# Set-up reworked to normalise the first batch from the resident residual tile and to load biases in four transfers, with the row-maximum units and PE fill work re-spaced inside each step

A Trainium2 kernel in raw Bass, reviewed for correctness before it was run.

## The reference

~~~python
import numpy as np
import jax
import jax.numpy as jnp
def _softmax(x, axis=-1):
    return jax.nn.softmax(x, axis=axis)
def _gelu(x):
    return jax.nn.gelu(x, approximate=True)
def _silu(x):
    return jax.nn.silu(x)
def _sigmoid(x):
    return jax.nn.sigmoid(x)
def _layernorm(x, axis=-1, eps=1e-5):
    m = jnp.mean(x, axis=axis, keepdims=True)
    v = jnp.var(x, axis=axis, keepdims=True)
    return (x - m) / jnp.sqrt(v + eps)
def _scatter_add(tgt, idx, src, axis=0):
    return tgt.at[idx].add(src)
def _segment_sum(src, seg, n):
    return jax.ops.segment_sum(src, seg, n)
kernel_name = 'mk_conv_seq_d1_conv_nchw512_d5b107'
def setup_inputs(seed: int = 0):
    np.random.seed(seed)
    _w = jnp.asarray
    def _rec_inputs():
        import jax
        import jax.numpy as jnp
        _gk = jax.random.key(seed)
        x = 7.22e-05 + 1 * jax.random.normal(jax.random.fold_in(_gk, 1), (16, 512, 32, 32), jnp.float32)
        return x
    x = _rec_inputs()
    def _L0_conv_setup():
        import jax, jax.numpy as jnp
        import numpy as np
        NUM_HEADS = 8
        NUM_GROUPS = 32
        EPS = 1e-05
        def group_norm(x, scale, bias):
            b, c, t = x.shape
            xg = x.reshape(b, NUM_GROUPS, c // NUM_GROUPS, t)
            mean = xg.mean(axis=(2, 3), keepdims=True)
            var = xg.var(axis=(2, 3), keepdims=True)
            xn = ((xg - mean) * jax.lax.rsqrt(var + EPS)).reshape(b, c, t)
            return xn * scale[None, :, None] + bias[None, :, None]
        key = jax.random.key(seed)
        ks = jax.random.split(key, 3)
        b, c, h, w = (16, 512, 32, 32)
        x = jax.random.normal(ks[0], (b, c, h, w), dtype=jnp.float32)
        gn_scale = jnp.ones((c,), jnp.float32)
        gn_bias = jnp.zeros((c,), jnp.float32)
        w_qkv = jax.random.normal(ks[1], (3 * c, c), jnp.float32) * c ** (-0.5)
        b_qkv = jnp.zeros((3 * c,), jnp.float32)
        w_proj = jax.random.normal(ks[2], (c, c), jnp.float32) * c ** (-0.5)
        b_proj = jnp.zeros((c,), jnp.float32)
        return {'x': x, 'gn_scale': gn_scale, 'gn_bias': gn_bias, 'w_qkv': w_qkv, 'b_qkv': b_qkv, 'w_proj': w_proj, 'b_proj': b_proj}
    _L0_conv_all = _L0_conv_setup()
    _L0_conv_in = {k: v for k, v in _L0_conv_all.items() if k in ('gn_scale', 'gn_bias', 'w_qkv', 'b_qkv', 'w_proj', 'b_proj', )}
    del _L0_conv_all
    return {
        "x": x,
        "L0_conv_gn_scale": _L0_conv_in["gn_scale"],
        "L0_conv_gn_bias": _L0_conv_in["gn_bias"],
        "L0_conv_w_qkv": _L0_conv_in["w_qkv"],
        "L0_conv_b_qkv": _L0_conv_in["b_qkv"],
        "L0_conv_w_proj": _L0_conv_in["w_proj"],
        "L0_conv_b_proj": _L0_conv_in["b_proj"],
    }
def reference(x, L0_conv_gn_scale, L0_conv_gn_bias, L0_conv_w_qkv, L0_conv_b_qkv, L0_conv_w_proj, L0_conv_b_proj):
    import jax
    import jax.numpy as jnp
    def _L0_conv_ref(x, gn_scale, gn_bias, w_qkv, b_qkv, w_proj, b_proj):
        import jax, jax.numpy as jnp
        import numpy as np
        NUM_HEADS = 8
        NUM_GROUPS = 32
        EPS = 1e-05
        def group_norm(x, scale, bias):
            b, c, t = x.shape
            xg = x.reshape(b, NUM_GROUPS, c // NUM_GROUPS, t)
            mean = xg.mean(axis=(2, 3), keepdims=True)
            var = xg.var(axis=(2, 3), keepdims=True)
            xn = ((xg - mean) * jax.lax.rsqrt(var + EPS)).reshape(b, c, t)
            return xn * scale[None, :, None] + bias[None, :, None]
        b, c, h, w = x.shape
        t = h * w
        xf = x.reshape(b, c, t)
        xn = group_norm(xf, gn_scale, gn_bias)
        qkv = jnp.einsum('oc,bct->bot', w_qkv, xn) + b_qkv[None, :, None]
        dh = c // NUM_HEADS
        qkv = qkv.reshape(b * NUM_HEADS, 3 * dh, t)
        q, k, v = jnp.split(qkv, 3, axis=1)
        scale = dh ** (-0.25)
        logits = jnp.einsum('bct,bcs->bts', q * scale, k * scale)
        weight = jax.nn.softmax(logits.astype(jnp.float32), axis=-1).astype(logits.dtype)
        attn = jnp.einsum('bts,bcs->bct', weight, v)
        attn = attn.reshape(b, c, t)
        out = jnp.einsum('oc,bct->bot', w_proj, attn) + b_proj[None, :, None]
        return (xf + out).reshape(b, c, h, w)
    def _gn(v, G=32, eps=1e-5):
        B_, C_, H_, W_ = v.shape
        g = v.reshape(B_, G, C_ // G, H_, W_)
        m = jnp.mean(g, axis=(2, 3, 4), keepdims=True)
        s = jnp.var(g, axis=(2, 3, 4), keepdims=True)
        return ((g - m) / jnp.sqrt(s + eps)).reshape(v.shape)
    def _ln_c(v, eps=1e-6):
        m = jnp.mean(v, axis=1, keepdims=True)
        s = jnp.var(v, axis=1, keepdims=True)
        return (v - m) / jnp.sqrt(s + eps)
    def _ln_t(v, eps=1e-5):
        m = jnp.mean(v, axis=-1, keepdims=True)
        s = jnp.var(v, axis=-1, keepdims=True)
        return (v - m) / jnp.sqrt(s + eps)
    def _to_tokens(v):
        B_, C_, H_, W_ = v.shape
        return v.reshape(B_, C_, H_ * W_).transpose(0, 2, 1)
    def _from_tokens(t, like):
        B_, C_, H_, W_ = like.shape
        return t.transpose(0, 2, 1).reshape(B_, C_, H_, W_)
    x = _L0_conv_ref(x, L0_conv_gn_scale, L0_conv_gn_bias, L0_conv_w_qkv, L0_conv_b_qkv, L0_conv_w_proj, L0_conv_b_proj)
    return x
_drawn_inputs = setup_inputs
def setup_inputs(seed=0):
    import zlib
    import numpy as np
    out = dict(_drawn_inputs(seed))
    spreads = {'L0_conv_gn_scale': (1.0, 0.545),
     'L0_conv_gn_bias': (0.0, 0.1),
     'L0_conv_b_qkv': (0.0, 0.1),
     'L0_conv_b_proj': (0.0, 0.1)}
    factors = {}
    for name, (base, spread) in spreads.items():
        noise = np.random.default_rng([zlib.crc32(name.encode()), seed]).standard_normal(out[name].shape)
        drawn = base * np.exp(spread * noise) if base else spread * noise
        out[name] = jnp.asarray(drawn.astype(out[name].dtype))
    for name, factor in factors.items():
        out[name] = (out[name] * factor).astype(out[name].dtype)
    return out
~~~

## The kernel before

This version passed the check below.

Parts that the change does not touch are left out, as marked.

~~~python
from contextlib import ExitStack
import concourse.bass as bass
from concourse import mybir
F32 = mybir.dt.float32
F32R = mybir.dt.float32r
F16 = mybir.dt.float16
ALU = mybir.AluOpType
ACT = mybir.ActivationFunctionType
AX = mybir.AxisListType
B, C, T = 16, 512, 1024
HEADS, DH = 8, 64
GROUPS, EPS = 32, 1e-5
P = 128
KT = C // P
PAIRS = HEADS // 2
ITERS = B * PAIRS
NS = T // P
HALF = 512
QK_SCALE = float(DH) ** -0.25
XN_MAX = 128.0
V_RANGE = 32768.0
P_SHIFT = 4 * 0.6931471805599453
VW = 2 * DH + 2
OT_BANK = 3
PL_ON_DVE = (5,)
MAX_EARLY = [(tt, 0) for tt in range(NS // 2)]
MAX_ORDER = MAX_EARLY + [(tt, u) for tt in range(NS) for u in (0, 1) if (tt, u) not in MAX_EARLY]
def slots_of(i_static, x, tail, prep, xprep):
    y = 1 - x
    row_maxima = iter([("max", y, tt, u) for tt, u in MAX_ORDER] if prep else [])
    def maxima(n):
        return [u for _, u in zip(range(n), row_maxima)]
    if x == 0:
        slots = [
            [("mean",)] * xprep + [("qk", y, 0)],
            [("qk", y, 1)] + [("var",)] * xprep + maxima(2),
            maxima(3),
            maxima(2) + [("ot", 0)] * tail + maxima(1),
            maxima(2) + [("ot", 1)] * tail + maxima(1),
            maxima(3) + [("proj", 0)] * tail,
            maxima(2) + [("proj", 1)] * tail,
            [("m", y)] + [("proj", 2)] * tail + [("vt", 1)] + [("proj", 3)] * tail,
        ]
    else:
        slots = [
            [("qk", y, 0)] * prep + [("proj", 4)] * tail,
            [("qk", y, 1)] * prep + [("proj", 5)] * tail,
            [("proj", 6)] * tail + maxima(2),
            maxima(2) + [("v", 0)] * prep + maxima(1),
            maxima(2) + [("v", 1)] * prep + maxima(1),
            maxima(4) + [("vt", 0)] * prep,
            maxima(4) + [("proj", 7)] * tail,
            [("m", y)] * prep,
        ]
    return slots
class Part:
    def __init__(self, base, first, last, tail, prep, xprep, steps=(0, 1)):
        self.base, self.first, self.last = base, first, last
        self.tail, self.prep, self.xprep, self.steps = tail, prep, xprep, steps
        self.slots = {}
        self.index = {}
        for x in steps:
            s = slots_of(None, x, tail, prep if x == 1 else True, xprep)
            self.slots[x] = s
            for slot in s:
                for u in slot:
                    self.index[u, x] = len(self.index)
        self.per = len(self.index)
        n = last - first + 1
# ... lines 70 to 88 left out
def attention_block(nc, x_in, gn_scale, gn_bias, w_qkv, b_qkv, w_proj, b_proj,
                    ident_in, group_in, mask_in, out, w_dram):
    ctx = ExitStack()
    def sb(name, shape, dt=F32):
        return ctx.enter_context(nc.sbuf_tensor(name, shape, dt))
    def sem(name):
        return ctx.enter_context(nc.semaphore(name))
    with ctx:
# ... lines 97 to 140 left out
        logits = ctx.enter_context(nc.psum_tensor("logits", [P, T], F32))
        o_ps = ctx.enter_context(nc.psum_tensor("o_ps", [P, 3 * HALF], F32))
        fill = [ctx.enter_context(nc.psum_tensor(f"fill{k}", [P, HALF], F32)) for k in range(3)]
# ... lines 144 to 179 left out
        y_done = sem("y_done")
        xn_hi = sem("xn_hi")
        xn_lo = sem("xn_lo")
        raw = [p_f[:, k * HALF:(k + 1) * HALF] for k in range(2)]
        gamma = p_f[:, 2 * HALF:3 * HALF]
        beta = p_f[:, 3 * HALF:4 * HALF]
        scaled = [p_f[:, (4 + k) * HALF:(5 + k) * HALF] for k in range(2)]
        waste = p_f[:, 6 * HALF:7 * HALF]
        wt_f = p_f[:, 7 * HALF:8 * HALF]
        st_h = [at_h[:, k * HALF:(k + 1) * HALF] for k in range(2)]
        st_l = [at_l[:, k * HALF:(k + 1) * HALF] for k in range(2)]
        NQK, NV, NP = HEADS, PAIRS, KT
        NW = NQK + NV + NP
        def w_rows(n):
            if n < NQK:
                r = n * 3 * DH
                return [(w_qkv[r:r + P, :], b_qkv[r:r + P], 0, P)]
            if n < NQK + NV:
                return [(w_qkv[r:r + DH, :], b_qkv[r:r + DH], x * DH, DH)
                        for x in range(2) for r in [(2 * (n - NQK) + x) * 3 * DH + 2 * DH]]
            r = (n - NQK - NV) * P
            return [(w_proj[r:r + P, :], b_proj[r:r + P], 0, P)]
        def w_loads(n):
            return len(w_rows(n))
        set_up = []
        for n in range(NW):
            set_up.append(("wt", n))
            if n >= NQK + NV:
                set_up.append(("pb", n - NQK - NV))
        first_x = len(set_up)
        for j in range(KT):
            set_up += [("mean", j), ("var", j)]
        number_of = {u: n for n, u in enumerate(set_up)}
        parts = parts_after(len(set_up))
        epilogue = parts[-1].end
        def for_parts(eng, body):
            for part in parts:
                if part.first == part.last:
                    body(part, part.first)
# ... lines 219 to 221 left out
        def wait(eng, s, value):
            if isinstance(value, int) and value <= 0:
                return
            eng.wait_ge(s, value)
        def o_tile(tt, a, b):
            at = (tt // OT_BANK) * HALF + (tt % OT_BANK) * VW
            return o_ps[:, at + a:at + b]
        def o_tiles(a, b):
            return o_ps[:, :].rearrange("p (g w) -> p g w", g=3)[:, :, 0:OT_BANK * VW] \
                .rearrange("p g (t w) -> p g t w", t=OT_BANK)[:, :, :, a:b]
        def nine(t):
            return t[:, :].rearrange("p (g t d) -> p g t d", g=3, t=OT_BANK)
        def v_cols(x, a, b):
            return v_t[x][:, :].rearrange("p (s w) -> p s w", s=NS)[:, :, a:b]
        def xn_at(t, batch, j, a, n):
            return t[:, bass.ds((batch % 2) * (KT * T) + j * T + a, n)]
        def wait_low(eng, n, s):
            k, s4 = (n, s - 4) if s >= 4 else (n - 1, s + 4)
            on_dve = s4 in PL_ON_DVE
            same = [t for t in range(NS) if (t in PL_ON_DVE) == on_dve]
            count = k * len(same) + same.index(s4) + 1
            wait(eng, pl_dve if on_dve else pl_pool, count)
        def wait_low_of(eng, n, s):
            on_dve = s in PL_ON_DVE
            same = [t for t in range(NS) if (t in PL_ON_DVE) == on_dve]
            eng.wait_ge(pl_dve if on_dve else pl_pool, n * len(same) + same.index(s) + 1)
        def wait_apart(eng, s, value):
            if isinstance(value, int):
                return wait(eng, s, value)
            value = eng.to_reg(value)
            eng.wait_ge(const_set, 6 + CONST_DVE)
            eng.wait_ge(s, value)
        block = ctx.enter_context(nc.Block())
        @block.sync
        def _(eng):
            eng.dma_start(ident[:, :], ident_in).then_inc(const_loaded, 16)
            eng.dma_start(group_mean[:, :], group_in).then_inc(const_loaded, 16)
            eng.dma_start(own_tile[:, :], mask_in).then_inc(const_loaded, 16)
            eng.dma_start(gamma, gn_scale.rearrange("(a n) -> a n", a=1).to_broadcast([P, C])).then_inc(const_loaded, 16)
            eng.dma_start(beta, gn_bias.rearrange("(a n) -> a n", a=1).to_broadcast([P, C])).then_inc(const_loaded, 16)
            for n in range(NW):
                for _, bias, p0, k in w_rows(n):
                    eng.dma_start(b_cols[p0:p0 + k, n:n + 1], bias.rearrange("(p a) -> p a", a=1))\
                        .then_inc(const_loaded, 16)
            for n in range(NW):
                if n >= 2:
                    eng.wait_ge(fill_ready, number_of["wt", n - 2] + 1)
                for src, _, p0, k in w_rows(n):
                    eng.dma_start(raw[n % 2][p0:p0 + k, :], src).then_inc(w_loaded[n % 2], 16)
                if n == 3:
                    for o in range(KT):
                        eng.dma_start(acc[:, o * T:(o + 1) * T], x_in[0, o * P:(o + 1) * P, :])\
                            .then_inc(acc_in, 16)
                    eng.dma_start(xs[:, :], x_in[0, 0:P, :]).then_inc(xs_in, 16)
            for j in range(1, KT):
                eng.wait_ge(xn_lo, j)
                eng.dma_start(xs[:, :], x_in[0, j * P:(j + 1) * P, :]).then_inc(xs_in, 16)
            for k in range(2):
                eng.wait_ge(w_stored[k], 16 * NW)
            eng.dma_start(w_qk[0][:, :].bitcast(F32), w_dram[0, :, 0, :]).then_inc(wqk_in[0], 16)
            eng.dma_start(w_v[:, :].bitcast(F32), w_dram[0, :, 2, :]).then_inc(wv_in, 16)
            def loads(part, i, closes=False, more_x=True):
                if i_max(part) < ITERS - 1:
                    wait(eng, qk_hi, 4 * (2 * i + 1) + 4)
                    eng.dma_start(w_qk[1][:, :].bitcast(F32), w_dram[(i + 1) % PAIRS, :, 1, :]).then_inc(wqk_in[1], 16)
                if more_x:
                    wait(eng, xn_lo, KT + i + 1)
                    k = i + 1
                    eng.dma_start(xs[:, :], x_in[k // PAIRS + 1, bass.ds((k % PAIRS) * P, P), :])\
                        .then_inc(xs_in, 16)
                if i_max(part) < ITERS - 2:
                    wait(eng, qk_hi, 4 * (2 * i + 2) + 4)
                    eng.dma_start(w_qk[0][:, :].bitcast(F32), w_dram[(i + 2) % PAIRS, :, 0, :]).then_inc(wqk_in[0], 16)
                    wait(eng, vt_hi, 2 * (i + 1) + 1)
                    eng.dma_start(w_v[:, :].bitcast(F32), w_dram[(i + 2) % PAIRS, :, 2, :]).then_inc(wv_in, 16)
                if part.first >= 0:
                    if part.tail:
                        wait(eng, fill_ready, part.number(i, ("proj", 2 * KT - 1), 1) + 1)
                    eng.dma_start(w_p[:, :].bitcast(F32), w_dram[i % PAIRS, :, 3, :]).then_inc(wp_in, 16)
                if closes:
                    finish_batch(part, i)
            def i_max(part):
                return part.last
            def finish_batch(part, i):
# ... lines 306 to 311 left out
                for o in range(KT):
                    eng.wait_ge(acc_out, 16 * KT * b)
                    eng.dma_start(acc[:, o * T:(o + 1) * T], x_in[b, o * P:(o + 1) * P, :])\
                        .then_inc(acc_in, 16)
            main = parts[2]
            for part in parts:
# ... lines 318 to 334 left out
        def _(eng):
            eng.memset(minus_half[:, :], -0.5).then_inc(const_set, 1)
            eng.memset(p_shift[:, :], P_SHIFT).then_inc(const_set, 1)
            eng.memset(one_row[:, :], 1.0).then_inc(const_set, 1)
            for x in range(2):
                eng.memset(v_t[x][:, :], 1.0).then_inc(const_set, 1)
            eng.memset(p_bias[:, :], 0.0).then_inc(const_set, 1)
            def inverse_std(n, number):
                eng.wait_ge(fill_free, number + 1)
                wait(eng, y_done, n)
                eng.tensor_tensor(rstd[:, :], var_eps[:, :], minus_half[:, :], ALU.pow)\
                    .then_inc(rstd_done, 1)
            def norm_tile(n, batch, j):
                eng.wait_ge(xn_hi, n + 1)
                eng.tensor_tensor(xn_at(xn_l, batch, j, 0, T), xs[:, :],
                                  xn_at(xn_h, batch, j, 0, T).bitcast(F32), ALU.subtract)\
                    .then_inc(xn_lo, 1)
            eng.wait_ge(const_set, 6 + CONST_DVE)
            for j in range(KT):
                inverse_std(j, number_of["var", j])
                norm_tile(j, 0, j)
            def low_parts(i, x, s):
                g = (2 * i + x) * NS + s
                eng.wait_ge(ph_done, g + 1)
                wait(eng, pv_done, g - 3)
                r = (s % 4) * T
                eng.tensor_tensor(p_l[:, r:r + T], p_f[:, r:r + T], p_h[:, r:r + T], ALU.subtract)\
                    .then_inc(pl_pool, 1)
            def body(part, i):
                if part.first < 0:
                    return
                for x in range(2):
                    for s in range(NS):
                        if x == 0 and s == 1 and part.xprep:
                            inverse_std(i + KT, part.number(i, ("var",), 0))
                        if s not in PL_ON_DVE:
                            low_parts(i, x, s)
                        if x == 0 and s == 4 and part.xprep:
                            norm_tile(i + KT, i // PAIRS + 1, i % PAIRS)
            for_parts(eng, body)
        @block.scalar
        def _(eng):
            eng.wait_ge(const_set, 6 + CONST_DVE)
            for n in range(NW):
                u = number_of["wt", n]
                eng.wait_ge(fill_ready, u + 1)
                if n >= 2:
                    eng.wait_ge(w_stored[n % 2], 32 * (n // 2))
                ps = fill[u % 3]
                if n < NQK:
                    eng.activation(st_h[n % 2], ps[:, :], ACT.Copy, scale=QK_SCALE).then_inc(wt_hi, 1)
                elif n < NQK + NV:
                    eng.activation(st_h[n % 2], ps[:, :], ACT.Copy).then_inc(wt_hi, 1)
                else:
                    o = n - NQK - NV
                    if o == 0:
                        eng.wait_ge(w_steps, W_STEPS)
                    if o >= 1:
                        eng.wait_ge(fill_ready, number_of["pb", o - 1] + 1)
                    eng.activation(wt_f, ps[:, :], ACT.Copy).then_inc(wt_raw, 1)
                    for k in range(KT):
                        a = eng.activation(st_h[n % 2][:, k * P:(k + 1) * P], ps[:, k * P:(k + 1) * P],
# ... lines 397 to 400 left out
                for part, st in enumerate((st_h, st_l)):
                    if n < NQK:
                        dst = w_dram[n // 2, :, n % 2, part * C:(part + 1) * C]
                        src = st[n % 2].bitcast(F32)
                    elif n < NQK + NV:
                        dst = w_dram[n - NQK, :, 2, part * C:(part + 1) * C]
                        src = st[n % 2].bitcast(F32)
                    else:
                        c = part * C + (n - NQK - NV) * P
                        dst = w_dram[:, :, 3, c:c + P].rearrange("k p c -> p k c")
                        src = st[n % 2].bitcast(F32).rearrange("p (k c) -> p k c", k=KT)
                    eng.dma_start(dst, src).then_inc(w_stored[n % 2], 16)
            def norm_tile(n, batch, j):
                wait_apart(eng, y_done, n + 1)
                eng.activation(xn_at(xn_h, batch, j, 0, T), xs[:, :], ACT.Copy).then_inc(xn_hi, 1)
            for j in range(KT):
                norm_tile(j, 0, j)
            def body(part, i):
                att = part.first >= 0
                for x in part.steps:
                    y = 1 - x
                    n = 2 * i + x
                    def high_parts(n, s):
                        g, r = n * NS + s, (s % 4) * T
                        eng.wait_ge(exp_done, g + 1)
                        wait(eng, pv_done, g - 3)
                        eng.activation(p_h[:, r:r + T], p_f[:, r:r + T], ACT.Copy).then_inc(ph_done, 1)
                    def second_k(half):
                        c = half * HALF
                        eng.wait_ge(qk_hi, 4 * (n + 1) + 2 * half + 2)
                        eng.activation(a_k[y][0:DH, c:c + HALF], a_k[y][DH:P, c:c + HALF].bitcast(F32),
                                       ACT.Copy).then_inc(k_copied, 1)
                    def of_unit(u):
                        ps = fill[part.bank(u, x)]
# ... lines 435 to 448 left out
                        elif u[0] == "ot":
                            c = u[1] * HALF
                            eng.activation(at_h[:, c:c + HALF], ps[:, :], ACT.Copy).then_inc(at_hi, 1)
                    for s in range(NS):
                        units = part.slots[x][s]
# ... lines 454 to 464 left out
                        if s == 1 and (att and not (x == 0 and part.first == 0)):
# ... lines 466 to 468 left out
                            eng.activation(nine(o_low), o_tiles(DH + 1, 2 * DH + 1), ACT.Copy)\
                                .then_inc(o_low_done, 1)
                        for u in units:
                            if u[0] in ("vt", "ot"):
                                of_unit(u)
                        if s == 1 and ("qk", y, 1) in units:
                            second_k(1)
                        if att:
                            high_parts(n, s)
                        if s == 2 and ("qk", y, 1) in part.slots[x][1]:
                            eng.wait_ge(qk_hi, 4 * (n + 1) + 4)
                            eng.dma_start(b_q[y][0:DH, :].bitcast(F32), a_q[y][0:DH, :].bitcast(F32))\
                                .then_inc(dup_q[y], 16)
                        if s == 0 and ("qk", y, 0) in units:
                            of_unit(("qk", y, 0))
                            second_k(0)
                        if x == 0 and s == 3 and part.xprep:
                            norm_tile(i + KT, i // PAIRS + 1, i % PAIRS)
            for_parts(eng, body)
            last = 2 * ITERS
            eng.wait_ge(pv_done, last * NS)
            eng.wait_ge(o_sum_done, last - 1)
            eng.wait_ge(r_done, last)
            eng.activation(nine(o_low), o_tiles(DH + 1, 2 * DH + 1), ACT.Copy).then_inc(o_low_done, 1)
            for h in range(2):
                u = epilogue + h
                eng.wait_ge(fill_ready, u + 1)
                eng.activation(at_h[:, h * HALF:(h + 1) * HALF], fill[u % 3][:, :], ACT.Copy)\
                    .then_inc(at_hi, 1)
        @block.vector
        def _(eng):
            eng.memset(o_ps[:, :], 1.0).then_inc(const_set, 1)
            eng.wait_ge(const_set, 6 + 1)
            for x in range(2):
                for u in range(2):
                    eng.tensor_copy(b_k[x][DH:DH + NS, u * HALF:(u + 1) * HALF], one_row[DH:DH + NS, :])\
                        .then_inc(const_set, 1)
            eng.wait_ge(const_loaded, 16 * (5 + NW + NV))
            count = 0
            def step(a):
                nonlocal count
                count += 1
                a.then_inc(w_steps, 1)
                eng.wait_ge(w_steps, count)
            seen = [0, 0]
            for n in range(NW):
                w = raw[n % 2]
                seen[n % 2] += 16 * w_loads(n)
                eng.wait_ge(w_loaded[n % 2], seen[n % 2])
                if n < NQK + NV:
                    if n >= 2:
                        eng.wait_ge(fill_ready, number_of["wt", n - 2] + 1)
                    step(eng.tensor_tensor_reduce(out=waste, in0=w, in1=beta, scale=1.0, scalar=0.0,
                                                  op0=ALU.mult, op1=ALU.add, accum_out=dots[:, n:n + 1]))
                    m = eng.tensor_tensor(scaled[n % 2], w, gamma, ALU.mult)
                    if n < NQK:
                        m.then_inc(w_scaled, 1)
                        step(eng.tensor_scalar(qk_bias[:, n:n + 1], dots[:, n:n + 1], b_cols[:, n:n + 1],
                                               QK_SCALE, ALU.add, ALU.mult))
                    else:
                        p = n - NQK
                        step(m)
                        step(eng.tensor_reduce(v_inv[:, p:p + 1], scaled[n % 2], AX.X, ALU.add,
# ... lines 532 to 550 left out
                else:
                    for k in range(KT):
                        a = eng.scalar_tensor_tensor(st_l[n % 2][:, k * P:(k + 1) * P],
                                                     ps[:, k * P:(k + 1) * P], v_inv[:, k:k + 1],
                                                     st_h[n % 2][:, k * P:(k + 1) * P].bitcast(F32),
                                                     ALU.mult, ALU.subtract)
                    a.then_inc(fill_free, 1)
                    o = n - NQK - NV
                    u = number_of["pb", o]
                    eng.wait_ge(fill_ready, u + 1)
                    eng.tensor_scalar(p_bias[:, o:o + 1], fill[u % 3][:, 0:1], b_cols[:, n:n + 1],
                                      None, ALU.add).then_inc(fill_free, 1)
            def stats(n):
                eng.wait_ge(xs_in, 16 * (n + 1))
                for h in range(2):
                    a = eng.bn_stats(bn[:, 6 * h:6 * h + 6], xs[:, h * HALF:(h + 1) * HALF])
                a.then_inc(bn_done, 1)
                wait_apart(eng, bn_done, 2 * n + 1)
                eng.bn_aggr(mv[:, :], bn[:, :]).then_inc(bn_done, 1)
            def mean_unit(n, number, bank):
                eng.wait_ge(fill_ready, number + 1)
                eng.tensor_copy(g_mean[:, :], fill[bank][:, 0:1]).then_inc(fill_free, 1)
                eng.wait_ge(fill_free, number + 1)
                eng.tensor_tensor(dev[:, :], mv[:, 0:1], g_mean[:, :], ALU.subtract).then_inc(x_steps, 1)
                eng.wait_ge(x_steps, 3 * n + 1)
                eng.tensor_tensor(var_in[:, :], dev[:, :], dev[:, :], ALU.mult).then_inc(x_steps, 1)
                eng.wait_ge(x_steps, 3 * n + 2)
                eng.tensor_tensor(var_in[:, :], var_in[:, :], mv[:, 1:2], ALU.add).then_inc(x_steps, 1)
            def var_unit(n, number, bank):
                eng.wait_ge(fill_ready, number + 1)
                eng.tensor_scalar(var_eps[:, :], fill[bank][:, 0:1], EPS, None, ALU.add)\
                    .then_inc(fill_free, 1)
            def normalise(n):
                eng.wait_ge(rstd_done, n + 1)
                eng.tensor_scalar(xs[:, :], xs[:, :], g_mean[:, 0:1], rstd[:, 0:1],
                                  ALU.subtract, ALU.mult).then_inc(y_done, 1)
            for j in range(KT):
                stats(j)
                mean_unit(j, number_of["mean", j], number_of["mean", j] % 3)
                var_unit(j, number_of["var", j], number_of["var", j] % 3)
                normalise(j)
            def low_parts(n, s):
                g = n * NS + s
                eng.wait_ge(ph_done, g + 1)
                wait(eng, pv_done, g - 3)
                r = (s % 4) * T
                eng.tensor_tensor(p_l[:, r:r + T], p_f[:, r:r + T], p_h[:, r:r + T], ALU.subtract)\
                    .then_inc(pl_dve, 1)
            def row_sums(n):
                eng.wait_ge(pv_done, (n + 1) * NS)
# ... lines 601 to 607 left out
            def normed(n, x):
# ... lines 609 to 612 left out
                rs = r_sum[:, 0:NS].rearrange("p (t a) -> p t a", a=1).to_broadcast([P, NS, DH])
                eng.tensor_tensor(dst, src, rs, ALU.mult).then_inc(o_n_done, 1)
            def attention_sum(u, number, bank, part, i, b):
                o, h = u[1] // 2, u[1] % 2
                eng.wait_ge(fill_ready, number + 1)
                if u[1] == 0:
                    eng.wait_ge(acc_in, 16 * KT * (b + 1))
                c = o * T + h * HALF
                p = (i - 1) % PAIRS
                eng.scalar_tensor_tensor(acc[:, c:c + HALF], fill[bank][:, :],
                                         p_bias[:, bass.ds(p * KT + o, 1)], acc[:, c:c + HALF],
                                         ALU.add, ALU.add).then_inc(fill_free, 1)
            def unit(part, i, x, u):
                n = 2 * i + x
                number, bank = part.number(i, u, x), part.bank(u, x)
# ... lines 628 to 642 left out
                elif u[0] == "max":
# ... lines 644 to 649 left out
                    if (tt, half) == MAX_ORDER[-1]:
                        eng.wait_ge(fill_free, number + 1)
                        eng.tensor_reduce(neg_max[:, :], row_max[:, :].rearrange("p (t h) -> p t h", h=2),
                                          AX.X, ALU.max, negate=True).then_inc(neg_done, 1)
                elif u[0] == "m":
                    h = u[1]
# ... lines 656 to 660 left out
                elif u[0] == "v":
                    eng.wait_ge(fill_ready, number + 1)
                    eng.tensor_copy(v_f[:, u[1] * HALF:(u[1] + 1) * HALF], ps[:, :]).then_inc(fill_free, 1)
                elif u[0] == "vt":
                    h = u[1]
# ... lines 666 to 669 left out
                elif u[0] == "ot":
                    c = u[1] * HALF
                    eng.wait_ge(at_hi, 2 * (i - 1) + u[1] + 1)
                    eng.tensor_tensor(at_l[:, c:c + HALF], ps[:, :], at_h[:, c:c + HALF].bitcast(F32),
                                      ALU.subtract).then_inc(fill_free, 1)
                elif u[0] == "proj":
                    attention_sum(u, number, bank, part, i, (i - 1) // PAIRS)
                elif u[0] == "mean":
                    mean_unit(i + KT, number, bank)
                elif u[0] == "var":
                    var_unit(i + KT, number, bank)
            def body(part, i):
                att = part.first >= 0
                for x in part.steps:
                    n = 2 * i + x
                    for s in range(NS):
                        prev = NS - 1 if s == 0 else s - 1
                        first_step = part.first == 0 and x == 0
                        if x == 0 and s == 0 and part.xprep:
                            stats(i + KT)
                        units = part.slots[x][s]
                        if units[:1] == [("m", 1 - x)]:
                            unit(part, i, x, units[0])
                            units = units[1:]
                        if att and prev in PL_ON_DVE and not (s == 0 and first_step):
                            low_parts(n - 1 if s == 0 else n, prev)
                        if s == 1 and ("qk", 1 - x, 1) in units:
                            unit(part, i, x, units[0])
                            units = units[1:]
                        if units[:1] == [("var",)]:
                            unit(part, i, x, units[0])
                            units = units[1:]
                        if s == 1 and att and not first_step:
                            row_sums(n - 1)
                            if units:
                                unit(part, i, x, units[0])
                                units = units[1:]
                            output(n - 1)
                        for u in units:
                            unit(part, i, x, u)
                        if s == 1 and att and not first_step:
                            normed(n - 1, 1 - x)
                        if x == 0 and s == 2 and part.xprep:
                            normalise(i + KT)
            for_parts(eng, body)
            last = 2 * ITERS
            if NS - 1 in PL_ON_DVE:
                low_parts(last - 1, NS - 1)
            row_sums(last - 1)
            output(last - 1)
            normed(last - 1, 1)
            for h in range(2):
                u = epilogue + h
                c = h * HALF
                eng.wait_ge(at_hi, 2 * (ITERS - 1) + h + 1)
                eng.tensor_tensor(at_l[:, c:c + HALF], fill[u % 3][:, :], at_h[:, c:c + HALF].bitcast(F32),
                                  ALU.subtract).then_inc(fill_free, 1)
            for k in range(2 * KT):
                u = epilogue + 2 + k
                attention_sum(("proj", k), u, u % 3, None, ITERS, B - 1)
        @block.tensor
        def _(eng):
            def bank_free(number):
                wait(eng, fill_free, number - 2)
            eng.wait_ge(const_loaded, 16 * (5 + NW + NV))
            eng.wait_ge(const_set, 6 + CONST_DVE)
            for n in range(NW):
                u = number_of["wt", n]
                bank_free(u)
                if n < NQK + NV:
                    eng.wait_ge(w_scaled, n + 1)
                    src = scaled[n % 2]
                else:
                    eng.wait_ge(w_loaded[n % 2], W_SEEN[n])
                    src = raw[n % 2]
                for k in range(KT):
                    a = eng.transpose(fill[u % 3][:, k * P:(k + 1) * P], src[:, k * P:(k + 1) * P],
                                      ident[:, :])
                a.then_inc(fill_ready, 1)
# ... lines 749 to 768 left out
            for j in range(KT):
                mean_unit(j, number_of["mean", j], number_of["mean", j] % 3)
                var_unit(j, number_of["var", j], number_of["var", j] % 3)
            def project(ps, w, batch, half, third):
                products = [(k, wp, xp) for k in range(KT) for wp, xp in ((0, xn_h), (0, xn_l), (1, xn_h))]
                n = len(products)
# ... lines 775 to 787 left out
            def turn_output(u, bank):
# ... lines 789 to 792 left out
                a.then_inc(fill_ready, 1)
            def unit(part, i, x, u):
                number, bank = part.number(i, u, x), part.bank(u, x)
                n = 2 * i + x
# ... lines 797 to 803 left out
                if after is not None:
                    due = max(due, part.index[after, x] + 1)
                (wait_apart if u[0] == "vt" else wait)(eng, fill_free, part.start(i) + due)
                if u[0] == "vt":
                    h = u[1]
# ... lines 809 to 831 left out
                elif u[0] == "proj":
                    if u[1] == 0:
                        eng.wait_ge(wp_in, 16 * i)
                    out_product(u, bank)
            def pieces_of(units):
                out = [(u, None) for u in units]
                for k, u in enumerate(units):
# ... lines 839 to 844 left out
            def piece(part, i, x, u, third):
# ... lines 846 to 853 left out
                if third == 0:
                    wait(eng, fill_free, part.start(i) + part.index[u, x] - 2)
                    if half == 0:
                        eng.wait_ge(loaded, 16 * (pair + 1))
                        if u[:2] == ("qk", 0):
                            eng.wait_ge(xn_lo, KT * (pair // PAIRS) + KT)
                a = project(ps, w, pair // PAIRS, half, third)
                if third == 2:
                    a.then_inc(fill_ready, 1)
            def scores(part, i, x, s):
# ... lines 864 to 878 left out
                a.then_inc(logits_ready, 1)
            def values(n, x, s, first, end):
                g = n * NS + s
                if first == 0:
# ... lines 883 to 895 left out
            def body(part, i):
                att = part.first >= 0
                for x in part.steps:
                    n = 2 * i + x
                    for s in range(NS):
                        units = pieces_of(part.slots[x][s])
                        if not att:
                            for u in units:
                                piece(part, i, x, *u)
                            continue
                        pn, px, ps = (n, x, s - 2) if s >= 2 else (n - 1, 1 - x, NS - 2 + s)
                        has_values = not (part.first == 0 and x == 0 and s < 2)
                        done = 0 if has_values else NS
                        if s == 0 and has_values:
                            values(pn, px, ps, 0, NS)
                            done = NS
                        if s == 1:
                            for u in [u for u in units if u[0][0] in ("qk", "var")]:
                                piece(part, i, x, *u)
                            units = [u for u in units if u[0][0] not in ("qk", "var")]
                        scores(part, i, x, s)
                        if s == 1 and has_values:
                            values(pn, px, ps, 0, NS)
                            done = NS
                        for k, u in enumerate(units):
                            piece(part, i, x, *u)
                            upto = (k + 1) * NS // len(units)
                            if upto > done and not (s == 2 and k == 0):
                                values(pn, px, ps, done, upto)
                                done = upto
                        if done < NS:
                            values(pn, px, ps, done, NS)
            for_parts(eng, body)
            last = 2 * ITERS
            values(last - 1, 1, NS - 2, 0, NS)
            values(last - 1, 1, NS - 1, 0, NS)
            eng.wait_ge(o_n_done, last)
            for h in range(2):
# ... lines 934 to 941 left out
CONST_DVE = 1 + 4
_LOADS = [1] * HEADS + [2] * PAIRS + [1] * KT
W_SEEN = [16 * sum(_LOADS[m] for m in range(n % 2, n + 1, 2)) for n in range(len(_LOADS))]
W_STEPS = 2 * HEADS + 6 * PAIRS - 0
def kernel(x, L0_conv_gn_scale, L0_conv_gn_bias, L0_conv_w_qkv, L0_conv_b_qkv, L0_conv_w_proj,
# ... lines 947 to 968 left out
    args = [nc.dram_tensor(k, a.shape, F32, kind="ExternalInput").ap() for k, a in arrays.items()]
    out = nc.dram_tensor("out", (B, C, T), F32, kind="ExternalOutput").ap()
    w_dram = nc.dram_tensor("w_dram", (PAIRS, P, 4, 2 * C), F32, kind="Internal").ap()
# ... lines 972 to 975 left out
~~~

## The change

The change shortens the set-up. The per-column bias loads become four strided DMAs, and the first batch's group norm reads `acc`, which already holds x, instead of reloading `xs` tile by tile. Normalised tiles alternate between `xs` and `v_f`, and the next tile's statistics run while the reciprocal deviation is pending. In the main loop the row-maximum units of the odd step are re-spaced. At s = 6 the vector engine frees one unit before its low part, and at s = 7 the tensor engine does five value tiles before the "m" unit.

~~~diff
--- before.py
+++ after.py
@@ -45,12 +45,12 @@
         slots = [
             [("qk", y, 0)] * prep + [("proj", 4)] * tail,
             [("qk", y, 1)] * prep + [("proj", 5)] * tail,
             [("proj", 6)] * tail + maxima(2),
-            maxima(2) + [("v", 0)] * prep + maxima(1),
-            maxima(2) + [("v", 1)] * prep + maxima(1),
-            maxima(4) + [("vt", 0)] * prep,
-            maxima(4) + [("proj", 7)] * tail,
+            maxima(2) + [("v", 0)] * prep + maxima(2),
+            maxima(2) + [("v", 1)] * prep + maxima(2),
+            maxima(2) + [("vt", 0)] * prep + maxima(1),
+            maxima(3) + [("proj", 7)] * tail,
             [("m", y)] * prep,
         ]
     return slots
 class Part:
@@ -189,25 +189,23 @@
         st_h = [at_h[:, k * HALF:(k + 1) * HALF] for k in range(2)]
         st_l = [at_l[:, k * HALF:(k + 1) * HALF] for k in range(2)]
         NQK, NV, NP = HEADS, PAIRS, KT
         NW = NQK + NV + NP
+        CONST_LOADS = 5 + 4
         def w_rows(n):
             if n < NQK:
                 r = n * 3 * DH
-                return [(w_qkv[r:r + P, :], b_qkv[r:r + P], 0, P)]
+                return [(w_qkv[r:r + P, :], 0, P)]
             if n < NQK + NV:
-                return [(w_qkv[r:r + DH, :], b_qkv[r:r + DH], x * DH, DH)
+                return [(w_qkv[r:r + DH, :], x * DH, DH)
                         for x in range(2) for r in [(2 * (n - NQK) + x) * 3 * DH + 2 * DH]]
             r = (n - NQK - NV) * P
-            return [(w_proj[r:r + P, :], b_proj[r:r + P], 0, P)]
-        def w_loads(n):
-            return len(w_rows(n))
+            return [(w_proj[r:r + P, :], 0, P)]
         set_up = []
         for n in range(NW):
             set_up.append(("wt", n))
             if n >= NQK + NV:
                 set_up.append(("pb", n - NQK - NV))
-        first_x = len(set_up)
         for j in range(KT):
             set_up += [("mean", j), ("var", j)]
         number_of = {u: n for n, u in enumerate(set_up)}
         parts = parts_after(len(set_up))
@@ -234,8 +232,10 @@
         def v_cols(x, a, b):
             return v_t[x][:, :].rearrange("p (s w) -> p s w", s=NS)[:, :, a:b]
         def xn_at(t, batch, j, a, n):
             return t[:, bass.ds((batch % 2) * (KT * T) + j * T + a, n)]
+        def first_y(j):
+            return (xs, v_f)[j % 2]
         def wait_low(eng, n, s):
             k, s4 = (n, s - 4) if s >= 4 else (n - 1, s + 4)
             on_dve = s4 in PL_ON_DVE
             same = [t for t in range(NS) if (t in PL_ON_DVE) == on_dve]
@@ -258,25 +258,28 @@
             eng.dma_start(group_mean[:, :], group_in).then_inc(const_loaded, 16)
             eng.dma_start(own_tile[:, :], mask_in).then_inc(const_loaded, 16)
             eng.dma_start(gamma, gn_scale.rearrange("(a n) -> a n", a=1).to_broadcast([P, C])).then_inc(const_loaded, 16)
             eng.dma_start(beta, gn_bias.rearrange("(a n) -> a n", a=1).to_broadcast([P, C])).then_inc(const_loaded, 16)
-            for n in range(NW):
-                for _, bias, p0, k in w_rows(n):
-                    eng.dma_start(b_cols[p0:p0 + k, n:n + 1], bias.rearrange("(p a) -> p a", a=1))\
-                        .then_inc(const_loaded, 16)
+            of_head = b_qkv.rearrange("(n r a) -> r n a", n=HEADS, a=1)
+            of_pair = b_qkv.rearrange("(n x r a) -> x r n a", n=PAIRS, x=2, a=1)
+            to = b_cols[:, :].rearrange("p (n a) -> p n a", a=1)
+            eng.dma_start(to[:, 0:NQK], of_head[0:P], allow_slow_non_contiguous=True).then_inc(const_loaded, 16)
+            for x in range(2):
+                eng.dma_start(to[x * DH:(x + 1) * DH, NQK:NQK + NV], of_pair[x, 2 * DH:3 * DH],
+                              allow_slow_non_contiguous=True)\
+                    .then_inc(const_loaded, 16)
+            eng.dma_start(to[:, NQK + NV:NW], b_proj.rearrange("(n r a) -> r n a", n=NP, a=1),
+                          allow_slow_non_contiguous=True)\
+                .then_inc(const_loaded, 16)
             for n in range(NW):
                 if n >= 2:
                     eng.wait_ge(fill_ready, number_of["wt", n - 2] + 1)
-                for src, _, p0, k in w_rows(n):
+                for src, p0, k in w_rows(n):
                     eng.dma_start(raw[n % 2][p0:p0 + k, :], src).then_inc(w_loaded[n % 2], 16)
                 if n == 3:
                     for o in range(KT):
                         eng.dma_start(acc[:, o * T:(o + 1) * T], x_in[0, o * P:(o + 1) * P, :])\
                             .then_inc(acc_in, 16)
-                    eng.dma_start(xs[:, :], x_in[0, 0:P, :]).then_inc(xs_in, 16)
-            for j in range(1, KT):
-                eng.wait_ge(xn_lo, j)
-                eng.dma_start(xs[:, :], x_in[0, j * P:(j + 1) * P, :]).then_inc(xs_in, 16)
             for k in range(2):
                 eng.wait_ge(w_stored[k], 16 * NW)
             eng.dma_start(w_qk[0][:, :].bitcast(F32), w_dram[0, :, 0, :]).then_inc(wqk_in[0], 16)
             eng.dma_start(w_v[:, :].bitcast(F32), w_dram[0, :, 2, :]).then_inc(wv_in, 16)
@@ -343,17 +346,17 @@
                 eng.wait_ge(fill_free, number + 1)
                 wait(eng, y_done, n)
                 eng.tensor_tensor(rstd[:, :], var_eps[:, :], minus_half[:, :], ALU.pow)\
                     .then_inc(rstd_done, 1)
-            def norm_tile(n, batch, j):
+            def norm_tile(n, batch, j, y):
                 eng.wait_ge(xn_hi, n + 1)
-                eng.tensor_tensor(xn_at(xn_l, batch, j, 0, T), xs[:, :],
+                eng.tensor_tensor(xn_at(xn_l, batch, j, 0, T), y[:, :],
                                   xn_at(xn_h, batch, j, 0, T).bitcast(F32), ALU.subtract)\
                     .then_inc(xn_lo, 1)
             eng.wait_ge(const_set, 6 + CONST_DVE)
             for j in range(KT):
                 inverse_std(j, number_of["var", j])
-                norm_tile(j, 0, j)
+                norm_tile(j, 0, j, first_y(j))
             def low_parts(i, x, s):
                 g = (2 * i + x) * NS + s
                 eng.wait_ge(ph_done, g + 1)
                 wait(eng, pv_done, g - 3)
@@ -369,9 +372,9 @@
                             inverse_std(i + KT, part.number(i, ("var",), 0))
                         if s not in PL_ON_DVE:
                             low_parts(i, x, s)
                         if x == 0 and s == 4 and part.xprep:
-                            norm_tile(i + KT, i // PAIRS + 1, i % PAIRS)
+                            norm_tile(i + KT, i // PAIRS + 1, i % PAIRS, xs)
             for_parts(eng, body)
         @block.scalar
         def _(eng):
             eng.wait_ge(const_set, 6 + CONST_DVE)
@@ -409,13 +412,13 @@
                         c = part * C + (n - NQK - NV) * P
                         dst = w_dram[:, :, 3, c:c + P].rearrange("k p c -> p k c")
                         src = st[n % 2].bitcast(F32).rearrange("p (k c) -> p k c", k=KT)
                     eng.dma_start(dst, src).then_inc(w_stored[n % 2], 16)
-            def norm_tile(n, batch, j):
+            def norm_tile(n, batch, j, y):
                 wait_apart(eng, y_done, n + 1)
-                eng.activation(xn_at(xn_h, batch, j, 0, T), xs[:, :], ACT.Copy).then_inc(xn_hi, 1)
+                eng.activation(xn_at(xn_h, batch, j, 0, T), y[:, :], ACT.Copy).then_inc(xn_hi, 1)
             for j in range(KT):
-                norm_tile(j, 0, j)
+                norm_tile(j, 0, j, first_y(j))
             def body(part, i):
                 att = part.first >= 0
                 for x in part.steps:
                     y = 1 - x
@@ -482,9 +485,9 @@
                         if s == 0 and ("qk", y, 0) in units:
                             of_unit(("qk", y, 0))
                             second_k(0)
                         if x == 0 and s == 3 and part.xprep:
-                            norm_tile(i + KT, i // PAIRS + 1, i % PAIRS)
+                            norm_tile(i + KT, i // PAIRS + 1, i % PAIRS, xs)
             for_parts(eng, body)
             last = 2 * ITERS
             eng.wait_ge(pv_done, last * NS)
             eng.wait_ge(o_sum_done, last - 1)
@@ -502,9 +505,9 @@
             for x in range(2):
                 for u in range(2):
                     eng.tensor_copy(b_k[x][DH:DH + NS, u * HALF:(u + 1) * HALF], one_row[DH:DH + NS, :])\
                         .then_inc(const_set, 1)
-            eng.wait_ge(const_loaded, 16 * (5 + NW + NV))
+            eng.wait_ge(const_loaded, 16 * CONST_LOADS)
             count = 0
             def step(a):
                 nonlocal count
                 count += 1
@@ -512,9 +515,9 @@
                 eng.wait_ge(w_steps, count)
             seen = [0, 0]
             for n in range(NW):
                 w = raw[n % 2]
-                seen[n % 2] += 16 * w_loads(n)
+                seen[n % 2] += 16 * len(w_rows(n))
                 eng.wait_ge(w_loaded[n % 2], seen[n % 2])
                 if n < NQK + NV:
                     if n >= 2:
                         eng.wait_ge(fill_ready, number_of["wt", n - 2] + 1)
@@ -559,12 +562,11 @@
                     u = number_of["pb", o]
                     eng.wait_ge(fill_ready, u + 1)
                     eng.tensor_scalar(p_bias[:, o:o + 1], fill[u % 3][:, 0:1], b_cols[:, n:n + 1],
                                       None, ALU.add).then_inc(fill_free, 1)
-            def stats(n):
-                eng.wait_ge(xs_in, 16 * (n + 1))
+            def stats(n, x):
                 for h in range(2):
-                    a = eng.bn_stats(bn[:, 6 * h:6 * h + 6], xs[:, h * HALF:(h + 1) * HALF])
+                    a = eng.bn_stats(bn[:, 6 * h:6 * h + 6], x[:, h * HALF:(h + 1) * HALF])
                 a.then_inc(bn_done, 1)
                 wait_apart(eng, bn_done, 2 * n + 1)
                 eng.bn_aggr(mv[:, :], bn[:, :]).then_inc(bn_done, 1)
             def mean_unit(n, number, bank):
@@ -579,17 +581,23 @@
             def var_unit(n, number, bank):
                 eng.wait_ge(fill_ready, number + 1)
                 eng.tensor_scalar(var_eps[:, :], fill[bank][:, 0:1], EPS, None, ALU.add)\
                     .then_inc(fill_free, 1)
-            def normalise(n):
+            def normalise(n, y, x):
                 eng.wait_ge(rstd_done, n + 1)
-                eng.tensor_scalar(xs[:, :], xs[:, :], g_mean[:, 0:1], rstd[:, 0:1],
+                eng.tensor_scalar(y[:, :], x, g_mean[:, 0:1], rstd[:, 0:1],
                                   ALU.subtract, ALU.mult).then_inc(y_done, 1)
+            eng.wait_ge(acc_in, 16 * KT)
+            x0 = [acc[:, j * T:(j + 1) * T] for j in range(KT)]
+            stats(0, x0[0])
             for j in range(KT):
-                stats(j)
                 mean_unit(j, number_of["mean", j], number_of["mean", j] % 3)
                 var_unit(j, number_of["var", j], number_of["var", j] % 3)
-                normalise(j)
+                if j + 1 < KT:
+                    stats(j + 1, x0[j + 1])
+                if j >= 2:
+                    eng.wait_ge(xn_lo, j - 1)
+                normalise(j, first_y(j), x0[j])
             def low_parts(n, s):
                 g = n * NS + s
                 eng.wait_ge(ph_done, g + 1)
                 wait(eng, pv_done, g - 3)
@@ -685,12 +693,14 @@
                     for s in range(NS):
                         prev = NS - 1 if s == 0 else s - 1
                         first_step = part.first == 0 and x == 0
                         if x == 0 and s == 0 and part.xprep:
-                            stats(i + KT)
+                            eng.wait_ge(xs_in, 16 * (i + 1))
+                            stats(i + KT, xs)
                         units = part.slots[x][s]
-                        if units[:1] == [("m", 1 - x)]:
-                            unit(part, i, x, units[0])
+                        if s == 6:
+                            for u in units[:1]:
+                                unit(part, i, x, u)
                             units = units[1:]
                         if att and prev in PL_ON_DVE and not (s == 0 and first_step):
                             low_parts(n - 1 if s == 0 else n, prev)
                         if s == 1 and ("qk", 1 - x, 1) in units:
@@ -709,9 +719,9 @@
                             unit(part, i, x, u)
                         if s == 1 and att and not first_step:
                             normed(n - 1, 1 - x)
                         if x == 0 and s == 2 and part.xprep:
-                            normalise(i + KT)
+                            normalise(i + KT, xs, xs[:, :])
             for_parts(eng, body)
             last = 2 * ITERS
             if NS - 1 in PL_ON_DVE:
                 low_parts(last - 1, NS - 1)
@@ -730,9 +740,9 @@
         @block.tensor
         def _(eng):
             def bank_free(number):
                 wait(eng, fill_free, number - 2)
-            eng.wait_ge(const_loaded, 16 * (5 + NW + NV))
+            eng.wait_ge(const_loaded, 16 * CONST_LOADS)
             eng.wait_ge(const_set, 6 + CONST_DVE)
             for n in range(NW):
                 u = number_of["wt", n]
                 bank_free(u)
@@ -916,8 +926,11 @@
                         scores(part, i, x, s)
                         if s == 1 and has_values:
                             values(pn, px, ps, 0, NS)
                             done = NS
+                        if s == NS - 1:
+                            done = 5
+                            values(pn, px, ps, 0, done)
                         for k, u in enumerate(units):
                             piece(part, i, x, *u)
                             upto = (k + 1) * NS // len(units)
                             if upto > done and not (s == 2 and k == 0):
~~~

## The check

The check is the build for the chip, then a run in the instruction-level simulator with its race detector on. The run must end, and the outputs must be finite and agree with the reference within bounds. The ways it can end:

A. it passes
B. a data race: two accesses to the same memory (SBUF, PSUM or DRAM) that nothing orders, a PSUM bank conflict among them
C. a semaphore race: a wait that different increments can meet, or an increment or clear that is not ordered with a wait and can change what the wait sees
D. deadlock or hang: instructions wait on each other for ever, whether the build finds the cycle, the simulator stops, or the run times out
E. NaN or inf turns up in an output or on the way
F. wrong values: finite, but they differ from the reference by more than the check allows
G. a read of memory that was never written or still holds another tile's data, or an access out of bounds
H. the build refuses the kernel: no space, an operand or instruction that the hardware rules do not allow, or a check of the builder such as low-precision accumulation
I. the chip stops the program with an error

## The review, before the run

**Unit counts.** The x = 1 maxima were 2+3+3+4+4 = 16 and are now 2+4+4+3+3 = 16, so `MAX_ORDER` is still fully consumed. `per` and the bank rotation keep their values. The last maximum stays in slot 6, ahead of `("m", y)`. Two maxima still precede each `v` unit, so the third-0 wait on `index - 2` names a unit freed from the previous slot.

**DVE at s = 6.** The first unit now precedes `low_parts(n, 5)`.
- That unit needs PE's `scores(6)`, which needs exp(5). It does not need low part 5.
- PE does the unit right after `scores(6)`, and its interleaved values are for s = 4, whose low parts come from Pool.
- With no `prep` the first unit is `("proj", 7)`, or nothing, and the loop over `units[:1]` tolerates both.
- At s = 7 "m" is still first in the list, and `prev` = 6 is not in `PL_ON_DVE`.

No cycle is found.

**PE at s = 7.** `values(pn, px, ps, 0, 5)` handles s = 5 and needs DVE's low part 5, issued after one s = 6 unit. Coverage is complete for every unit count:
- Four units give (5,6) and (6,8).
- Two units or one give (5,8).
- No units fall to `if done < NS`.

**const_loaded.** Five constants plus one head, two pair and one projection transfer make 9. Both visible waits use `16 * CONST_LOADS` = 144.

**Bias indices.** The head view gives `b_qkv[192n + p]`. The pair view gives `b_qkv[(2n+x)*192 + 128 + r]` on partitions 64x and up. The projection view gives `b_proj[128n + r]`. All equal the old slices, and the 16 columns are covered. The strided form relies on `allow_slow_non_contiguous`, which cannot be confirmed from the visible code.

**xs_in.** Four increments disappear, and the wait drops from `16 * (i + KT + 1)` to `16 * (i + 1)`. The load issued for i = -1 brings k = 0, so i = 0 finds 16.

**xs reuse.** `normalise(2)` waits for `xn_lo` ≥ 1. Pool raises `xn_lo` only after `xn_hi`, so both ACT's and Pool's reads are covered. The first DMA into `xs` waits for `xn_lo` ≥ `KT`.

**v_f reuse.** `normalise(3)` waits for `xn_lo` ≥ 2. The prologue's first `v` copy follows `fill_ready` from PE, which has already waited for `xn_lo` ≥ 4 in its `("qk", 0, …)` unit. The `v` copies index two halves of 512, which fits a [P, T] tile.

**acc.** DVE waits for `acc_in` ≥ 64, the sum of the four batch-0 transfers. The next `acc` loads come only behind `acc_out`. `attention_sum` writes it much later on the same engine.

**Hoisted `stats(j + 1)`.**
- `mv` is overwritten after `var_unit(j)` has seen `fill_ready`, which follows `mean_unit(j)`'s last `mv` read through `x_steps`.
- PE's mean read of `mv` is closed by `mean_unit(j)`'s own `fill_ready` wait.
- `bn` is closed by `bn_done` through PE.
- `var_eps` is protected because `normalise(j)` waits on `rstd_done` before `var_unit(j + 1)`.
- `rstd` is protected by Pool's `y_done` wait.

**Least trusted place.** `normalise(j)` reads `g_mean`, and `mean_unit(j + 1)` then rewrites it with `tensor_copy(g_mean…)`. In the old order the `xs` reload chain separated them. Now `fill_ready` for the next mean depends on `stats(j + 1)`, which precedes `normalise(j)`, so no semaphore separates read from write. It is a write after a read on one in-order engine. The Trainium skill's PSUM page calls that queue strict FIFO, and its VectorE page holds the next op until the pipe drains and reports stale data only for a read after a write. The value is therefore safe. Only a detector that also demands a semaphore for same-engine write-after-read would object.

**Numerics.** The same values are reduced and normalised, only from another buffer. Removing `first_x` and `w_loads` breaks no visible use.

Chances: A 74%, B 11%, C 2%, D 4%, E 1%, F 2%, G 1%, H 4%, I 1%.

Forecast: A.

## The result

The version failed with a data race.

~~~text
RaceCondition: Single-core race (core 0)
WRITE(g_mean) without proper synchronization with prior op READ(g_mean) which is DVE instruction #113, but this WRITE is only synchronized with DVE instructions through #112.
Prior Instruction I-2369 : DVE TensorScalarPtr wait:S[rstd_done]>=1 out=[dt.float32@xs_set:[[1024, 128], [1, 1024]]] in=[dt.float32@acc_set:[[4096, 128], [1, 1024]], dt.float32@g_mean_set:[[1, 128], [1, 1]], dt.float32@rstd_set:[[1, 128], [1, 1]]] op0=AluOpType.subtract reverse0=False op1=AluOpType.mult reverse1=False apply_transpose=False is_tensor_scalar_addr=False is_scalar_tensor_tensor=False is_tensor_tensor_scan=False negate_second_output=False  update:S[y_done]++1
Current Instruction I-2371 : DVE TensorCopy wait:S[fill_ready]>=23 out=[dt.float32@g_mean_set:[[1, 128], [1, 1]]] in=[dt.float32@fill1_set:[[512, 128], [1, 1]]]  update:S[fill_free]++1
~~~

## The repair

A later version passed the same check. Against the failing version:

~~~diff
--- before.py
+++ after.py
@@ -591,18 +591,19 @@
             stats(0, x0[0])
             for j in range(KT):
                 mean_unit(j, number_of["mean", j], number_of["mean", j] % 3)
                 var_unit(j, number_of["var", j], number_of["var", j] % 3)
                 if j + 1 < KT:
                     stats(j + 1, x0[j + 1])
                 if j >= 2:
                     eng.wait_ge(xn_lo, j - 1)
                 normalise(j, first_y(j), x0[j])
+                eng.wait_ge(y_done, j + 1)
             def low_parts(n, s):
                 g = n * NS + s
                 eng.wait_ge(ph_done, g + 1)
                 wait(eng, pv_done, g - 3)
                 r = (s % 4) * T
                 eng.tensor_tensor(p_l[:, r:r + T], p_f[:, r:r + T], p_h[:, r:r + T], ALU.subtract)\
                     .then_inc(pl_dve, 1)
             def row_sums(n):
                 eng.wait_ge(pv_done, (n + 1) * NS)
~~~

## Why

**The fault.** In the set-up loop on the vector engine, `normalise(j, first_y(j), x0[j])` reads `g_mean[:, 0:1]` as a per-partition scalar. The next trip's `mean_unit(j + 1, …)` overwrites it with `eng.tensor_copy(g_mean[:, :], fill[bank][:, 0:1])`. No semaphore that the vector engine waits on between the two shows that the read has finished.

**Which trips the message names.** `set_up` holds 16 `wt` units and 4 `pb` units, so mean 0 is number 20, var 0 is 21 and mean 1 is 22.
- `mean_unit(1, …)` waits for `fill_ready` ≥ 23 and reads bank 22 % 3 = 1. The tool prints `wait:S[fill_ready]>=23` and `fill1_set`.
- The prior instruction waits `rstd_done` ≥ 1, reads `acc_set` and writes `xs_set`. That is `normalise(0, xs, x0[0])`.

**Why it was ordered before.** In the old loop `stats(j)` began with `eng.wait_ge(xs_in, 16 * (n + 1))`. For j = 1 the load behind that count was issued only after `eng.wait_ge(xn_lo, j)`. Pool raises `xn_lo` after `xn_hi`, and ScalarE raises `xn_hi` after `y_done`. So the wait on `xs_in` carried the completion of `normalise(0)` back to the vector engine before `mean_unit(1)`.

**What the change did.** It removed the reloads of `xs` and the `xs_in` wait in this loop, and it moved `stats(j + 1, …)` ahead of `normalise(j, …)`. The mean that the PE sends for trip 1 needs only `stats(1)`, which is issued before `normalise(0)`. Hence `fill_ready` ≥ 23 can vouch for the vector engine's work up to that point and no further. This fits "only synchronized with DVE instructions through #112" against a read that is #113. That #112 is the `bn_aggr` of `stats(1)` is inferred, since the PE's `mean_unit` is left out.

**Do other waits help?** Pool's `wait(eng, y_done, n)` reaches the vector engine through `rstd_done` ≥ 2, but only at `normalise(1)`, after the overwrite. The wait `eng.wait_ge(xn_lo, j - 1)` starts at j = 2 and protects `xs` and `v_f`. By the same count, `mean_unit(2)` and `mean_unit(3)` lack proof for `normalise(1)` and `normalise(2)`. The run stopped at the first pair, so those two are not run.

The main loop keeps the chain. `eng.wait_ge(xs_in, 16 * (i + 1))` still follows a load that waited for `xn_lo`.

**The repair.** The one added line is `eng.wait_ge(y_done, j + 1)`. `normalise(j)` is the (j+1)-th increment of `y_done`, so the wait passes only when that instruction has completed its read of `g_mean`. It is a real ordering edge on every trip, not a way to hide the report.

The rest of the change is untouched in the passing version. The bias transfers, the re-spaced maxima, the early unit at s = 6, the five value tiles at s = 7 and the use of `v_f` therefore have nothing to do with the failure.

The evidence does not settle whether the simulated values were wrong, because the run ended at the report.

## On a chip

Harm on a chip looks unlikely but is not shown. The Trainium skill's "VectorE: DVE Perf Modes" page says the next op normally starts only once the pipe is empty, and its measured stale results are reads after writes. It also says an op that is not held starts earlier, and it gives no measurement of a write after a read on one engine.

## The review in hindsight

The review found the exact pair of accesses and the reason the order was lost: "Now `fill_ready` for the next mean depends on `stats(j + 1)`, which precedes `normalise(j)`, so no semaphore separates read from write." It then chose A with 11% on B.

The step that went wrong is "The value is therefore safe. Only a detector that also demands a semaphore for same-engine write-after-read would object." It answered whether the value could be wrong, while the check runs a race detector that asks whether an ordering exists. That the detector trusts an engine's program order was assumed and never tested against the code.

The kernel gave a hint the other way, though a weak one. `step` waits on `w_steps` after each op it issues, so successive writes of `waste` on the vector engine are separated by a semaphore. `mean_unit` waits on `fill_free` and `x_steps` between neighbouring ops of one engine, but there the later op reads what the earlier one wrote, so those waits do not show what the detector asks of a write after a read. In the old loop the overwrite of `g_mean` was also covered, through `xs_in`. With the hazard located and its cover removed, B deserved far more than 11%.

The reading of the page was also too firm: it gives no measurement of a write after a read.

## What to carry to other kernels

When a change removes a reload or a wait, list every hazard that wait closed indirectly, including small scratch tiles such as a [P, 1] statistic that the transfer never touched. When work is hoisted ahead of a consumer, recount what the next trip's semaphore vouches for, since it may now stop one instruction short. The race detector in this run reported a write after a read on the same engine, so issue order alone did not satisfy it. A wait on the reader's own completion semaphore closed the gap.
